# A change to a kernel

A Trainium2 kernel in raw Bass. Each change is traced through the code before it is run; then its result is given, and at the end why.

## The inputs

From the reference program:

~~~python
kernel_name = 'mk_conv_attn_hybrid_d2_conv_nchw256_r2_8e67aa'
~~~

The reference program's inputs, by name, type and shape:

~~~text
x: float32 [2, 128, 32, 32]
L0_conv_gn_weight: float32 [128]
L0_conv_gn_bias: float32 [128]
L0_conv_qkv_weight: float32 [384, 128]
L0_conv_out_weight: float32 [128, 128]
L0_conv_out_bias: float32 [128]
L1_attn_Wk: float32 [128, 128]
L1_attn_bk: float32 [128]
L1_attn_Wq: float32 [128, 128]
L1_attn_bq: float32 [128]
L1_attn_Wv: float32 [128, 128]
L1_attn_bv: float32 [128]
L1_attn_Wr: float32 [128, 128]
L1_attn_br: float32 [128]
L1_ffn_Wr: float32 [128, 8]
L1_ffn_br: float32 [8]
L1_ffn_ln_g: float32 [8, 128]
L1_ffn_ln_b: float32 [8, 128]
L1_ffn_W1: float32 [8, 128, 512]
L1_ffn_b1: float32 [8, 512]
L1_ffn_W2: float32 [8, 512, 128]
L1_ffn_b2: float32 [8, 128]
~~~

## The kernel

This version passes the check below. Parts that the changes do not touch are left out, as marked.

~~~python
import concourse.bass as bass
from concourse import mybir
from contextlib import ExitStack
from math import sqrt
def build_program(nc, x, gn_weight, gn_bias, qkv_weight, out_weight, out_bias, Wk, bk, Wq, bq, Wv, bv, Wr, br,
                  router_w, router_b, ln_g, ln_b, W1, b1, W2, b2, out):
    f32, f32r = mybir.dt.float32, mybir.dt.float32r
    i32, u32 = mybir.dt.int32, mybir.dt.uint32
    ALU, ACT, AX = mybir.AluOpType, mybir.ActivationFunctionType, mybir.AxisListType.X
    B, C, H_, W_ = x.shape
    L = H_ * W_
    P = 128
    J = L // P
    HALF = 512
# ... lines 15 to 17 left out
    QT, KT = L // P, L // P
    STEPS = 2 * KT
    SCORE_SCALE = 1.0 / sqrt(C)
    HEADS1, HK = 8, 16
    E, D, HID = W1.shape
    HC = HID // P
# ... lines 24 to 29 stand in the diff
    SPLIT = 3 * HD
    STACK = SPLIT + 2
# ... lines 32 to 39 stand in the diff
        room = [0]
        ctx.enter_context(nc.sbuf_tensor("slab", [P, 208 * 1024 - 512], mybir.dt.uint8))
        start = (base + 31) // 32 * 32
        def at(name, shape, dt, offset):
# ... lines 44 to 50 stand in the diff
            return t
        def sem(name):
            return ctx.enter_context(nc.semaphore(name))
        w1 = sb("w1", [P, E, HID])
        bias1 = sb("bias1", [P, E, HID])
        w2 = sb("w2", [P, E, HC, D])
        bias2 = sb("bias2", [P, E, D])
# ... lines 58 to 62 left out
        ident = sb("ident", [P, P])
        ones = sb("ones", [P, P])
        upper = sb("upper", [P, P])
        gmat = sb("gmat", [P, P])
# ... lines 67 to 78 stand in the diff
        wrow = attn[:, 0, :].rearrange("p (j c) -> p j c", j=8)
        gn_row, vrow = attn[0:2, 1, 0:P], attn[0:3 + 2 * E, 1, P:2 * P]
        hl_at = room[0]
        q_hi, q_lo, k_hi, k_lo = ([sb(name, [P, L], f32r), at(name + "1", [P, L], f32r, 4 * L * i)[0]]
                                  for i, name in enumerate(("q_hi", "q_lo", "k_hi", "k_lo")))
        stack_at = room[0]
        Qs = sb("Qs", [P, B, HEADS0, L], f32r)
        Ks = sb("Ks", [P, B, HEADS0, L], f32r)
        QV, o = at("QV", [P, J, 2, P], f32, hl_at)
        QT_sb, o = at("QT_sb", [P, L], f32, o)
        F, o = at("F", [P, J, P], f32, o)
        assert o <= stack_at
        EK, EKT = xn[:, 0, :], xn[:, 1, :].rearrange("p (j k) -> p j k", j=J)
        CT, M1 = xn[:, 0, 0:P], xn[:, 0, P:2 * P]
# ... lines 93 to 100 stand in the diff
        GT, o = at("GT", [P, 2, HC, P], f32, o)
        Y, o = at("Y", [P, NB, D], f32, o)
        YG, o = at("YG", [P, B, 2 * J, D], f32, o)
        OUT, o = at("OUT", [P, B, L], f32, o)
        assert o <= stack_at + 2 * B * HEADS0 * L * 4
# ... lines 106 to 109 left out
        rstd = sb("rstd", [P, 2 + 3 * B, J])
        lst = sb("lst", [P, J, 6])
        lmv = sb("lmv", [P, J, 2])
        pm = sb("pm", [P, 2, QH, 2])
# ... lines 114 to 123 stand in the diff
        lg = sb("lg", [P, J, E])
        lst2 = sb("lst2", [P, J, 4])
        top = sb("top", [P, J, 8])
        topi = sb("topi", [P, J, 8], u32)
        topf = sb("topf", [P, J, 2])
        wts = sb("wts", [P, B, J, 2])
        mask = sb("mask", [P, E, J])
        cnt_i = sb("cnt_i", [P, E], i32)
# ... lines 132 to 138 stand in the diff
        def bank(i, n=1):
            return ps[:, i * HALF:(i + n) * HALF]
        ld_x = [sem(f"ld_x{b}") for b in range(B)]
        ld_wqkv, ld_w, ld_gn, ld_vec, ld_rows = sem("ld_wqkv"), sem("ld_w"), sem("ld_gn"), sem("ld_vec"), sem("ld_rows")
        ld_w1, ld_b1, ld_w2, ld_b2 = sem("ld_w1"), sem("ld_b1"), sem("ld_w2"), sem("ld_b2")
        stack_in = [sem(f"stack_in{u}") for u in range(UNITS)]
        stack_in_pool = sem("stack_in_pool")
# ... lines 146 to 152 stand in the diff
        dve_chain, pool_chain = sem("dve_chain"), sem("pool_chain")
        ident_ready, consts_ready = sem("ident_ready"), sem("consts_ready")
        wT_ready, wT_sb = sem("wT_ready"), sem("wT_sb")
        vcol_ready, vcol_sb = sem("vcol_ready"), sem("vcol_sb")
        gn_in, gn_out = sem("gn_in"), sem("gn_out")
        var_ready, rstd_ready = sem("var_ready"), sem("rstd_ready")
        xn_ready, resid_ready = sem("xn_ready"), sem("resid_ready")
        qkv_ready, hi_ready, qk_split, v_sb = sem("qkv_ready"), sem("hi_ready"), sem("qk_split"), sem("v_sb")
        slot_ready, slot_used = sem("slot_ready"), sem("slot_used")
        mhl_ready, mrow_ready = sem("mhl_ready"), sem("mrow_ready")
        st_ready, exp_done, pv_done, o_used = sem("st_ready"), sem("exp_done"), sem("pv_done"), sem("o_used")
        proj_ready, t_sb, F_ready = sem("proj_ready"), sem("t_sb"), sem("F_ready")
        keys_ready, kneg_ready, ek_ready = sem("keys_ready"), sem("kneg_ready"), sem("ek_ready")
        qv_ready, qv_sb = sem("qv_ready"), sem("qv_sb")
        ekT_ready, ekT_sb = sem("ekT_ready"), sem("ekT_sb")
        qsub_ready, qexp_ready, qn_ready = sem("qsub_ready"), sem("qexp_ready"), sem("qn_ready")
        ctx_ready, ct_sb, m1_ready, m1_sb = sem("ctx_ready"), sem("ct_sb"), sem("m1_ready"), sem("m1_sb")
        qT_ready, qT_sb, att_ready, n2_ready = sem("qT_ready"), sem("qT_sb"), sem("att_ready"), sem("n2_ready")
        n2T_ready, n2T_sb, lg_ready = sem("n2T_ready"), sem("n2T_sb"), sem("lg_ready")
        lsub_ready, lexp_ready = sem("lsub_ready"), sem("lexp_ready")
        mask_ready, cum_ready, slots_ready, tab_ready = sem("mask_ready"), sem("cum_ready"), sem("slots_ready"), sem("tab_ready")
        x2_ready = sem("x2_ready")
        xT_ready, xT_sb, h_ready, h_sb = sem("xT_ready"), sem("xT_sb"), sem("h_ready"), sem("h_sb")
        g_ready, gT_ready, gT_sb = sem("g_ready"), sem("gT_ready"), sem("gT_sb")
        y_ready, y_sb = sem("y_ready"), sem("y_sb")
        mix_ready, outT_ready, out_sb = sem("mix_ready"), sem("outT_ready"), sem("out_sb")
        def head(u, hd):
            return 2 * (u % PAIRS) + hd
        SP_LOADS = 2
        GN_BANK = (3, 1)
        QV_BANK = ((0, 0), (2, 4))
        STRIDE = 2 * NB
        TURNS = (TILES - 5) // STRIDE
        LOOP_FROM = NT - 2 - STRIDE * TURNS
        LOOP_TO = LOOP_FROM + STRIDE * TURNS
        LAST = NT + 3
        assert LOOP_FROM - 3 >= TILES
        order = [(k, i) for k in range(2 * UNITS) for i in range(RING - 1)]
        for k in range(2 * UNITS):
            order.insert(min(RING * (k + 1) + 1, len(order)), (k, "rows"))
        assert len(order) == SLOTS
        place = {slot: g for g, slot in enumerate(order)}
        AHEAD = RING + 12
        def slots_by(s):
# ... lines 197 to 203 left out
        LAYER1_AT_TILE = {"before": "residual project tokens_stats tokens keys keys_exp query_value0 query_value1",
# ... lines 205 to 211 left out
        def expert_steps(engine, step, layer1):
            for s in range(LOOP_FROM):
                step(s, 0)
                run_parts(layer1, LAYER1_AT_TILE, s, 1)
            with engine.Fori(0, TURNS) as turn:
                for s in range(LOOP_FROM, LOOP_FROM + STRIDE):
                    step(s, turn)
            for s in range(LOOP_TO, LAST):
                step(s, 0)
        def is_tile(t):
            return 0 <= t < NT
# ... lines 223 to 229 left out
        def _(sp):
            sp.dma_start(X[:, 0, :], x[0].rearrange("c h w -> c (h w)")).then_inc(ld_x[0], 16)
            for i, v in enumerate((gn_weight, gn_bias)):
                sp.dma_start(gn_row[i:i + 1, :], v.rearrange("(a c) -> a c", a=1)).then_inc(ld_gn, 16)
            sp.dma_start(X[:, 1, :], x[1].rearrange("c h w -> c (h w)")).then_inc(ld_x[1], 16)
            for i, v in enumerate((out_bias, bk, br)):
                sp.dma_start(vrow[i:i + 1, :], v.rearrange("(a c) -> a c", a=1)).then_inc(ld_vec, 16)
            for i, v in enumerate((ln_g, ln_b)):
                sp.dma_start(vrow[3 + i * E:3 + (i + 1) * E, :], v).then_inc(ld_vec, 16)
            sp.dma_start(bqv[:, 0, :], bq.rearrange("(a c) -> a c", a=1).broadcast_to([P, P])).then_inc(ld_rows, 16)
            sp.dma_start(bqv[:, 1, :], bv.rearrange("(a c) -> a c", a=1).broadcast_to([P, P])).then_inc(ld_rows, 16)
            sp.dma_start(rb[:, :], router_b.rearrange("(a c) -> a c", a=1).broadcast_to([P, E])).then_inc(ld_rows, 16)
            sp.dma_start(rw[:, :], router_w).then_inc(ld_rows, 16)
            sp.wait_ge(consts_ready, 1)
            sp.dma_start(Ks[SPLIT:STACK, :, :, :].bitcast(f32).rearrange("s b n (t q) -> s (b n t) q", q=P),
                         ones[:, :]).then_inc(ones_in, 16)
            def stacks(u):
                b = u // PAIRS
                sp.wait_ge(hi_ready, 2 * b + 2)
                sp.wait_ge(qk_split, 2 * b + 2)
                for hd in range(2):
                    for dst, src in stack_loads(u, hd)[0:SP_LOADS if u == 0 and hd else None]:
                        sp.dma_start(dst, src).then_inc(stack_in[u], 16)
            def max_rows(u, qh):
                b, k = u // PAIRS, 2 * u + qh
                sp.wait_ge(mrow_ready, k + 1)
                for hd in range(2):
                    dst = Qs[SPLIT:STACK, b, head(u, hd), qh * HALF:(qh + 1) * HALF]
                    sp.dma_start(dst.bitcast(f32).rearrange("s (t q) -> s t q", t=QH),
# ... lines 259 to 264 left out
            for u in range(PAIRS, UNITS):
                sp.wait_ge(stack_in[u], 16 * 12)
            sp.dma_start(w1[:, :, :], W1.rearrange("e d h -> d e h")).then_inc(ld_w1, 16)
            max_rows(0, 1)
            sp.dma_start(bias1[:, :, :].rearrange("p e h -> p (e h)"),
                         b1.rearrange("(a e) h -> a (e h)", a=1).broadcast_to([P, E * HID])).then_inc(ld_b1, 16)
            max_rows(1, 0)
            for e in range(E):
                sp.dma_start(w2[:, e, :, :], W2[e].rearrange("(c p) d -> p c d", p=P)).then_inc(ld_w2, 16)
            sp.dma_start(bias2[:, :, :].rearrange("p e h -> p (e h)"),
# ... lines 275 to 305 stand in the diff
            sp.wait_ge(stored, 16 * B)
        @block.gpsimd
        def _(pool):
            chain = [0]
            def link(ins):
                chain[0] += 1
                ins.then_inc(pool_chain, 1)
                pool.wait_ge(pool_chain, chain[0])
            def select(t, pattern, base_, mult, op, fill):
                link(nc.gpsimd.affine_select(out=t, in_=t, compare_op=op, fill=fill, base=base_, pattern=pattern,
                                             channel_multiplier=mult))
            link(nc.gpsimd.memset(ident[:, :], 0.0))
            select(ident[:, :], [[-1, P]], 0, 1, ALU.not_equal, 1.0)
            nc.gpsimd.memset(minus_half[:, :], -0.5).then_inc(ident_ready, 1)
            def blocks(t, value, size):
                link(nc.gpsimd.memset(t[:, :], value))
                v = t[:, :].rearrange("p (g i) -> p g i", i=size)
                select(v, [[-size, P // size], [0, size]], 0, 1, ALU.is_ge, 0.0)
                select(v, [[size, P // size], [0, size]], size - 1, -1, ALU.is_ge, 0.0)
# ... lines 325 to 334 left out
            for dst, src in stack_loads(0, 1)[SP_LOADS:]:
                pool.dma_start(dst, src).then_inc(stack_in_pool, 16)
            pool.wait_ge(vcol_sb, 2)
            for b in range(B):
                pool.wait_ge(xn_ready, b + 1)
                nc.gpsimd.tensor_scalar(X[:, b, :], X[:, b, :], vcol[:, 2:3], None, ALU.add).then_inc(resid_ready, 1)
            blocks(bmask, 1.0, HK)
            link(nc.gpsimd.memset(upper[:, :], 1.0))
            select(upper[:, :], [[1, P]], 0, -1, ALU.is_gt, 0.0)
            nc.gpsimd.iota(iota_e[:, :], [[1, E]], base=0, channel_multiplier=0,
                           allow_small_or_imprecise_dtypes=True)
            nc.gpsimd.iota(t_iota[:, :, :], [[P, TILES], [0, E]], base=0, channel_multiplier=0,
# ... lines 347 to 361 stand in the diff
                for j in range(J):
                    between(j)
# ... lines 364 to 377 stand in the diff
            scatter(0, lambda j: rsqrt(B + 3) if j == J - 2 else None)
# ... lines 379 to 386 stand in the diff
                src = qkv_weight[n * SPLIT:(n + 1) * SPLIT, :].rearrange("(s i) c -> i s c", s=3)
                act.dma_start(wrow[n * HD:(n + 1) * HD, 0:3, :], src).then_inc(ld_wqkv, 16)
            for n, w in enumerate((out_weight, Wq, Wv, Wk, Wr)):
                act.dma_start(wrow[:, 3 + n, :], w).then_inc(ld_w, 16)
# ... lines 391 to 393 left out
            def split(b):
                act.wait_ge(qkv_ready, 3 * b + 1)
                nc.scalar.activation(q_hi[b][:, :], bank(4, 2), ACT.Copy, scale=SCORE_SCALE).then_inc(hi_ready, 1)
                act.wait_ge(qkv_ready, 3 * b + 2)
                nc.scalar.activation(k_hi[b][:, :], bank(6, 2), ACT.Copy).then_inc(hi_ready, 1)
                act.wait_ge(qkv_ready, 3 * b + 3)
                nc.scalar.activation(vT[:, b, :, :].rearrange("p t c -> p (t c)"), bank(2, 2), ACT.Copy).then_inc(v_sb, 1)
            def exps(u, step):
                s = u * STEPS + step
                act.wait_ge(st_ready, s + 1)
                if s >= 3:
                    act.wait_ge(pv_done, s - 2)
                nc.scalar.activation(probs[:, s % 3, :], bank(2 + 2 * (s % 2), 2), ACT.Exp).then_inc(exp_done, 1)
            def a_tokens(b):
                act.wait_ge(proj_ready, b + 1)
                nc.scalar.activation(t2[:, b, :, :].rearrange("p j c -> p (j c)"), bank(2 * b, 2),
                                     ACT.Copy).then_inc(t_sb, 1)
            def a_key_exp(b):
                act.wait_ge(kneg_ready, b + 1)
                nc.scalar.activation(EK, bank(0, 2), ACT.Exp, bias=kneg[:, 1:2],
                                     accum_out=ksum[:, 0:1]).then_inc(ek_ready, 1)
            def a_keyT(b):
                act.wait_ge(ekT_ready, b + 1)
                nc.scalar.activation(xn[:, 1, :], bank(0, 2), ACT.Copy).then_inc(ekT_sb, 1)
# ... lines 418 to 421 left out
            def a_queryT(b):
                act.wait_ge(qT_ready, b + 1)
                nc.scalar.activation(QT_sb[:, :], bank(0, 2), ACT.Copy).then_inc(qT_sb, 1)
            def a_tokenT(b):
                act.wait_ge(n2T_ready, b + 1)
                nc.scalar.activation(QT_sb[:, :], bank(0, 2), ACT.Copy).then_inc(n2T_sb, 1)
# ... lines 428 to 441 left out
            run_parts(layer1, LAYER1_AT_TILE, "before", 1)
            def expert_step(s, turn):
                n = s + STRIDE * turn
                if is_tile(s):
                    p = s % NB
                    act.wait_ge(h_sb, n + 1)
                    if s >= NB:
                        act.wait_ge(gT_ready, n - 2)
                    nc.scalar.activation(G[:, p, :], H1[:, p, :], ACT.Gelu).then_inc(g_ready, 1)
                if is_tile(s - 2):
# ... lines 452 to 455 left out
                    nc.scalar.activation(GT[:, p, :, :].rearrange("p c t -> p (c t)"), bank(4 + p),
                                         ACT.Copy).then_inc(gT_sb, 1)
            expert_steps(act, expert_step, layer1)
            for b in range(B):
                v = OUT[:, b, :].rearrange("c (d j) -> c d j", j=J)
                for g in range(GROUPS):
                    k = GROUPS * b + g
                    act.wait_ge(outT_ready, k + 1)
                    nc.scalar.activation(v[:, :, 2 * g:2 * g + 2],
                                         bank(k % 2)[:, 0:2 * P].rearrange("c (j d) -> c d j", j=2),
                                         ACT.Copy).then_inc(out_sb, 1)
        @block.tensor
        def _(pe):
            pe.wait_ge(ident_ready, 1)
            pe.wait_ge(ld_gn, 16 * 2)
            nc.tensor.transpose(ps[:, 2 * HALF:2 * HALF + 2], gn_row, ident[0:2, 0:2]).then_inc(vcol_ready, 1)
            pe.wait_ge(ld_wqkv, 16 * HEADS0)
            for j in range(3):
                last = nc.tensor.transpose(ps[:, j * P:(j + 1) * P], wrow[:, j, :], ident[:, :])
            last.then_inc(wT_ready, 1)
            def weight_transposes():
# ... lines 477 to 479 left out
                for j in range(5):
                    nc.tensor.transpose(ps[:, j * P:(j + 1) * P], wrow[:, 3 + j, :], ident[:, :])
                n = 3 + 2 * E
                nc.tensor.transpose(ps[:, 5 * P:5 * P + n], vrow, ident[0:n, 0:n]).then_inc(wT_ready, 1)
            def group_stats(b, i):
# ... lines 485 to 487 left out
                src = gmv[:, b, 0:1] if i == 0 else gtmp[:, b, 1:2]
                nc.tensor.matmul(bank(GN_BANK[b])[:, i:i + 1], gmat[:, :], src,
                                 start=True, stop=True).then_inc(gn_out, 1)
            def queries_keys(b):
# ... lines 492 to 494 left out
                for i, at_ in ((0, 4), (1, 6)):
                    if b:
                        pe.wait_ge(qk_split, i + 1)
                    for h in range(2):
                        last = nc.tensor.matmul(bank(at_ + h), wT[:, i, :], xn[:, b, h * HALF:(h + 1) * HALF],
                                                start=True, stop=True)
                    last.then_inc(qkv_ready, 1)
            def values_of(b):
# ... lines 503 to 506 left out
                for t in range(KT):
                    last = nc.tensor.matmul(ps[:, 2 * HALF + t * P:2 * HALF + (t + 1) * P],
                                            xn[:, b, t * P:(t + 1) * P], wT[:, 2, :], start=True, stop=True)
# ... lines 510 to 566 left out
            def t_residual(b):
# ... lines 568 to 572 left out
                for j in range(J):
                    nc.tensor.matmul(bank(2 * b, 2)[:, j * P:(j + 1) * P], X[:, b, j::J], ident[:, :],
                                     start=j % 4 == 0, stop=False)
            def t_project(b):
                pe.wait_ge(o_used, 4 * b + 4)
                for j in range(J):
                    last = nc.tensor.matmul(bank(2 * b, 2)[:, j * P:(j + 1) * P], attn[:, b, j::J], wT[:, 3, :],
                                            start=False, stop=j % 4 == 3)
                last.then_inc(proj_ready, 1)
            def t_keys(b):
# ... lines 583 to 585 left out
                for h in range(2):
                    last = nc.tensor.matmul(bank(h), wT[:, 6, :], F[:, 4 * h:4 * h + 4, :].rearrange("d j c -> d (j c)"),
                                            start=True, stop=True)
                last.then_inc(keys_ready, 1)
            def t_query_value(b, h):
# ... lines 591 to 595 left out
                for i in range(J // 2):
                    last = nc.tensor.matmul(bank(QV_BANK[b][h], 2)[:, i * 2 * P:(i + 1) * 2 * P], F[:, 4 * h + i, :],
                                            wT[:, 4:6, :].rearrange("d w k -> d (w k)"), start=True, stop=True)
                last.then_inc(qv_ready, 1)
            def t_keyT(b):
                pe.wait_ge(ek_ready, b + 1)
                pe.wait_ge(qv_sb, 2 * b + 2)
                for j in range(J):
                    last = nc.tensor.transpose(ps[:, j * P:(j + 1) * P], EK[:, j * P:(j + 1) * P], ident[:, :])
# ... lines 605 to 610 left out
            def t_fold(b):
                pe.wait_ge(ct_sb, b + 1)
                nc.tensor.matmul(ps[:, HALF:HALF + P], CT, wT[:, 7, :], start=True, stop=True).then_inc(m1_ready, 1)
            def t_queryT(b):
                pe.wait_ge(qn_ready, b + 1)
                pe.wait_ge(m1_sb, b + 1)
                for j in range(J):
                    last = nc.tensor.transpose(ps[:, j * P:(j + 1) * P], QV[:, j, 0, :], ident[:, :])
                last.then_inc(qT_ready, 1)
            def t_attend(b):
                pe.wait_ge(qT_sb, b + 1)
                for h in range(2):
                    last = nc.tensor.matmul(bank(h), M1, QT_sb[:, h * HALF:(h + 1) * HALF], start=True, stop=True)
                last.then_inc(att_ready, 1)
            def t_tokenT(b):
                pe.wait_ge(n2_ready, b + 1)
                for j in range(J):
                    last = nc.tensor.transpose(ps[:, j * P:(j + 1) * P], F[:, j, :], ident[:, :])
# ... lines 629 to 635 left out
            def t_counts(b):
                pe.wait_ge(mask_ready, b + 1)
                m = mask[:, :, :].rearrange("p e j -> p (e j)")
                nc.tensor.matmul(ps[:, HALF:HALF + E * J], upper[:, :], m, start=True, stop=True)
                nc.tensor.matmul(ps[:, HALF + E * J:HALF + 2 * E * J], ones[:, :], m, start=True,
# ... lines 641 to 674 left out
            run_parts(layer1, LAYER1_AT_TILE, "before", 1)
            def x_transpose(s, turn):
                n = s + STRIDE * turn
                pe.wait_ge(x_in[s % NB], 16 * (s // NB + 1 + STRIDE // NB * turn))
                if s == 0:
# ... lines 680 to 686 stand in the diff
                if key not in expert_of:
                    if s in (0, TILES):
                        pe.wait_ge(tab_ready, s // TILES + 1)
                    expert_of[key] = pe.value_load(tab[0:1, bass.ds(s + STRIDE * turn, 1)], min_val=0, max_val=E - 1)
                return expert_of[key]
            def expert_step(s, turn):
                n = s + STRIDE * turn
# ... lines 694 to 696 left out
                if is_tile(s):
                    e = load_expert(s, turn)
                    pe.wait_ge(xT_sb, n + 1)
                    nc.tensor.matmul(bank(2 + s % 2), XTT[:, s % NB, :], w1[:, e, :], start=True,
                                     stop=True).then_inc(h_ready, 1)
                if is_tile(s - 2):
                    pe.wait_ge(g_ready, n - 1)
                    for c in range(HC):
                        last = nc.tensor.transpose(bank(4 + s % 2)[:, c * P:(c + 1) * P],
                                                   G[:, (s - 2) % NB, c * P:(c + 1) * P], ident[:, :])
                    last.then_inc(gT_ready, 1)
                if is_tile(s + 1):
                    load_expert(s + 1, turn)
                if is_tile(s + 2):
                    x_transpose(s + 2, turn)
                if is_tile(s - 3):
                    p = (s - 3) % 2
                    e = load_expert(s - 3, turn)
                    pe.wait_ge(gT_sb, n - 2)
                    if is_tile(s + 1):
                        pe.wait_ge(xT_sb, n + 2)
                    else:
                        pe.wait_ge(y_sb, n - 4)
                    for c in range(HC):
                        last = nc.tensor.matmul(bank(6 + p)[:, 0:D], GT[:, p, c, :], w2[:, e, c, :], start=c == 0,
# ... lines 722 to 727 left out
            for b in range(B):
                for g in range(GROUPS):
                    k = GROUPS * b + g
# ... lines 731 to 733 left out
                    for j in range(2):
                        last = nc.tensor.transpose(bank(k % 2)[:, j * P:(j + 1) * P], t2[:, b, 2 * g + j, :], ident[:, :])
                    last.then_inc(outT_ready, 1)
        @block.vector
        def _(dve):
            chain = [0]
            def link(ins):
                chain[0] += 1
                ins.then_inc(dve_chain, 1)
                dve.wait_ge(dve_chain, chain[0])
            dve.wait_ge(vcol_ready, 1)
            nc.vector.tensor_copy(vcol[:, 0:2], ps[:, 2 * HALF:2 * HALF + 2]).then_inc(vcol_sb, 1)
            dve.wait_ge(vcol_sb, 1)
            gn_w, gn_b, bk_c, br_c = (vcol[:, i:i + 1] for i in (0, 1, 3, 4))
            def norm_mean(b):
                dve.wait_ge(ld_x[b], 16)
                for h in range(2):
                    last = nc.vector.bn_stats(gst[:, b, h, :], X[:, b, h * HALF:(h + 1) * HALF])
                link(last)
                nc.vector.bn_aggr(gmv[:, b, :], gst[:, b, :, :]).then_inc(gn_in, 1)
            def norm_variance(b):
                dve.wait_ge(gn_out, 2 * b + 1)
                gm, d = gtmp[:, b, 2:3], gtmp[:, b, 0:1]
                link(nc.vector.tensor_copy(gm, bank(GN_BANK[b])[:, 0:1]))
                link(nc.vector.tensor_tensor(d, gmv[:, b, 0:1], gm, ALU.subtract))
                nc.vector.scalar_tensor_tensor(gtmp[:, b, 1:2], d, d, gmv[:, b, 1:2], ALU.mult, ALU.add).then_inc(gn_in, 1)
                dve.wait_ge(gn_out, 2 * b + 2)
                nc.vector.tensor_scalar_add(ve[:, b, 0:1], bank(GN_BANK[b])[:, 1:2], EPS).then_inc(var_ready, 1)
            def norm_scale(b):
# ... lines 763 to 766 left out
                nc.vector.tensor_scalar(xn[:, b, :], X[:, b, :], sc, gtmp[:, b, 3:4], ALU.mult,
                                        ALU.subtract).then_inc(xn_ready, 1)
            def split(b, i):
                dve.wait_ge(hi_ready, 2 * b + i + 1)
                if i == 0:
                    nc.vector.scalar_tensor_tensor(q_lo[b][:, :], bank(4, 2), SCORE_SCALE, q_hi[b][:, :].bitcast(f32),
                                                   ALU.mult, ALU.subtract).then_inc(qk_split, 1)
                else:
                    nc.vector.tensor_tensor(k_lo[b][:, :], bank(6, 2), k_hi[b][:, :].bitcast(f32),
                                            ALU.subtract).then_inc(qk_split, 1)
            def max_slot(g):
                k, i = order[g]
                if i != "rows":
                    hd, t, h = i // (2 * QH), (i // 2) % QH, i % 2
                    dve.wait_ge(slot_ready, g + 1)
                    nc.vector.tensor_reduce(pm[:, hd, t, h:h + 1], bank(g % 2), AX, ALU.max).then_inc(slot_used, 1)
# ... lines 783 to 794 left out
                nc.vector.tensor_copy(mrow[:, :], ps[0:4 * QH, (g % 2) * HALF:(g % 2) * HALF + P]).then_inc(mrow_ready, 1)
                dve.wait_ge(mrow_ready, k + 1)
                dve.sem_inc(slot_used, 1)
            def normalise(u, qh):
# ... lines 799 to 803 left out
                link(nc.vector.transpose(sums[:, :], bank(6 + o % 2)[64:128, :]))
                link(nc.vector.reciprocal(rec16[:, :], sums[:, :].rearrange("p (k c) -> p k c", c=32)[:, :, 0]))
                link(nc.vector.transpose(rec[:, :].rearrange("p (k c) -> p k c", c=32),
                                         rec16[:, :].unsqueeze(2).broadcast_to([64, HALF // 32, 32])))
                nc.vector.tensor_tensor(attn[64 * pair:64 * pair + 64, b, qh * HALF:(qh + 1) * HALF],
                                        bank(6 + o % 2)[0:64, :], rec[:, :], ALU.mult).then_inc(o_used, 1)
            def norm_stats(src, i):
                for j in range(J):
                    last = nc.vector.bn_stats(lst[:, j, :], src[:, j, :])
# ... lines 813 to 817 left out
            def norm_apply(src, dst, i, done):
                dve.wait_ge(rstd_ready, i + 1)
                for j in range(J):
                    last = nc.vector.tensor_scalar(dst[:, j, :], src[:, j, :], lmv[:, j, 0:1], rstd[:, i, j:j + 1],
                                                   ALU.subtract, ALU.mult)
                last.then_inc(done, 1)
# ... lines 824 to 826 left out
            def v_tokens(b):
                norm_apply(t2[:, b, :, :], F, B + 3 * b, F_ready)
            def v_key_max(b):
                dve.wait_ge(keys_ready, b + 1)
                link(nc.vector.tensor_reduce(kneg[:, 0:1], bank(0, 2), AX, ALU.max, negate=True))
                nc.vector.tensor_scalar(kneg[:, 1:2], kneg[:, 0:1], bk_c, bk_c, ALU.subtract, ALU.add).then_inc(kneg_ready, 1)
            def v_query_value(b, h):
                dve.wait_ge(qv_ready, 2 * b + h + 1)
                nc.vector.tensor_tensor(QV[:, 4 * h:4 * h + 4, :, :].rearrange("p j w k -> p j (w k)"),
                                        bank(QV_BANK[b][h], 2).rearrange("p (j k) -> p j k", j=4),
                                        bqv[:, :, :].rearrange("p w k -> p (w k)").unsqueeze(1).broadcast_to([P, 4, 2 * P]),
                                        ALU.add).then_inc(qv_sb, 1)
            def spread_query(i):
                return qst[:, :, :, i].unsqueeze(3).broadcast_to([P, J, HEADS1, HK])
# ... lines 841 to 845 left out
            def v_queries(b):
                dve.wait_ge(qexp_ready, b + 1)
                q = QV[:, :, 0, :].rearrange("p j (h k) -> p j h k", k=HK)
                link(nc.vector.tensor_reduce(qst[:, :, :, 1], q, AX, ALU.add))
# ... lines 850 to 856 left out
            def v_fold(b):
# ... lines 858 to 860 left out
                nc.vector.tensor_scalar_mul(M1, ps[:, HALF:HALF + P], ksum[:, 1:2]).then_inc(m1_sb, 1)
            def v_attend(b):
                dve.wait_ge(att_ready, b + 1)
                t = t2[:, b, :, :].rearrange("p j c -> p (j c)")
                link(nc.vector.scalar_tensor_tensor(t, bank(0, 2), br_c, t, ALU.add, ALU.add))
            def v_stats(b):
                norm_stats(t2[:, b, :, :], B + 3 * b + 1)
            def v_norm(b):
                norm_apply(t2[:, b, :, :], F, B + 3 * b + 1, n2_ready)
            def v_stats2(b):
# ... lines 871 to 877 stand in the diff
                dve.wait_ge(lg_ready, b + 1)
                link(nc.vector.tensor_tensor(lg[:, :, :], ps[:, 0:J * E].rearrange("p (j e) -> p j e", j=J),
                                             rb[:, :].unsqueeze(1).broadcast_to([P, J, E]), ALU.add))
                link(nc.vector.tensor_reduce(lst2[:, :, 0], lg[:, :, :], AX, ALU.max))
                nc.vector.tensor_tensor(lg[:, :, :], lg[:, :, :], spread_gate(0), ALU.subtract).then_inc(lsub_ready, 1)
            def v_route(b):
                dve.wait_ge(lexp_ready, b + 1)
                link(nc.vector.tensor_reduce(lst2[:, :, 1], lg[:, :, :], AX, ALU.add))
                link(nc.vector.reciprocal(lst2[:, :, 2], lst2[:, :, 1]))
                link(nc.vector.tensor_tensor(lg[:, :, :], lg[:, :, :], spread_gate(2), ALU.mult))
                for j in range(J):
                    last = nc.vector.max(top[:, j, :], lg[:, j, :])
                link(last)
                for j in range(J):
# ... lines 892 to 897 stand in the diff
                                        lst2[:, :, 0].unsqueeze(2).broadcast_to([P, J, 2]), ALU.mult)
            def v_choose(b):
                for w in range(2):
                    last = nc.vector.tensor_tensor(hot[:, w, :, :], iota_e[:, :].unsqueeze(2).broadcast_to([P, E, J]),
                                                   topf[:, :, w].unsqueeze(1).broadcast_to([P, E, J]), ALU.is_equal)
                link(last)
                nc.vector.tensor_tensor(mask[:, :, :], hot[:, 0, :, :], hot[:, 1, :, :], ALU.add).then_inc(mask_ready, 1)
            def v_slots(b):
                dve.wait_ge(cum_ready, b + 1)
                link(nc.vector.tensor_copy(tot.rearrange("p e j -> p (e j)"), ps[:, HALF + E * J:HALF + 2 * E * J]))
                link(nc.vector.tensor_tensor_scan(incl.rearrange("p e j -> p (e j)"),
                                                  seg[:, :, :].rearrange("p e j -> p (e j)"),
                                                  tot.rearrange("p e j -> p (e j)"), 0.0, ALU.mult, ALU.add))
                nc.vector.tensor_tensor(slotv, incl, tot, ALU.subtract)
                link(nc.vector.tensor_scalar_add(cnt_i[:, :], incl[:, :, J - 1], float(P - 1)))
                link(nc.vector.tensor_scalar(cnt_i[:, :], cnt_i[:, :], 7, 7, ALU.arith_shift_right, ALU.logical_shift_left))
                link(nc.vector.tensor_copy(cnt[:, 0, :], cnt_i[:, :]))
                link(nc.vector.tensor_tensor_scan(cnt[:, 1, :], ones[:, 0:E], cnt[:, 0, :], 0.0, ALU.mult, ALU.add))
                link(nc.vector.tensor_tensor(cnt[:, 2, :], cnt[:, 1, :], cnt[:, 0, :], ALU.subtract))
                link(nc.vector.tensor_tensor(slotv, slotv,
                                             cnt[:, 2, :].unsqueeze(2).broadcast_to([P, E, J]), ALU.add))
                link(nc.vector.tensor_tensor(slotv, slotv,
                                             ps[:, HALF:HALF + E * J].rearrange("p (e j) -> p e j", e=E), ALU.add))
                for w in range(2):
                    link(nc.vector.tensor_tensor(hot[:, w, :, :], hot[:, w, :, :], slotv, ALU.mult))
# ... lines 923 to 931 stand in the diff
                      "attend": [v_attend], "stats": [v_stats],
                      "stats2": [v_stats2], "queries_scaled": [v_queries_scaled], "choose": [v_choose],
                      "norm": [v_norm], "norm2": [v_norm2], "logits": [v_gates], "route": [v_route],
                      "counts": [v_slots]}
# ... lines 936 to 958 left out
            run_parts(layer1, LAYER1_AT_TILE, "before", 1)
            expert_of = {}
            def load_expert(s, turn):
                key = (s, isinstance(turn, int))
                if key not in expert_of:
                    if s in (0, TILES):
                        dve.wait_ge(tab_ready, s // TILES + 1)
                    expert_of[key] = dve.value_load(tab[0:1, bass.ds(s + STRIDE * turn, 1)], min_val=0, max_val=E - 1)
                return expert_of[key]
            def x_copy(s, turn):
# ... lines 969 to 974 stand in the diff
                n = s + STRIDE * turn
                if s == 0:
                    x_copy(0, 0)
                    x_copy(1, 0)
                if is_tile(s):
                    e = load_expert(s, turn)
                    if is_tile(s + 2):
                        load_expert(s + 2, turn)
                    dve.wait_ge(h_ready, n + 1)
                    if s >= NB:
                        dve.wait_ge(g_ready, n - 2)
                    nc.vector.tensor_tensor(H1[:, s % NB, :], bank(2 + s % 2), bias1[:, e, :], ALU.add).then_inc(h_sb, 1)
                if is_tile(s + 2):
                    x_copy(s + 2, turn)
                if is_tile(s - 3):
                    t = s - 3
                    e = load_expert(t, turn)
                    dve.wait_ge(y_ready, n - 2)
                    if t >= NB:
                        dve.wait_ge(y_out[t % NB], 16 * (t // NB + STRIDE // NB * turn))
                    nc.vector.tensor_tensor(Y[:, t % NB, :], bank(6 + t % 2)[:, 0:D], bias2[:, e, :],
                                            ALU.add).then_inc(y_sb, 1)
            dve.wait_ge(ld_b1, 16)
            dve.wait_ge(ld_b2, 16)
# ... lines 999 to 1005 stand in the diff
                            last = nc.vector.scalar_tensor_tensor(t, YG[:, b, 2 * j + w, :], wts[:, b, j, w:w + 1], t,
                                                                  ALU.mult, ALU.add)
                        if w == 0:
                            link(last)
# ... lines 1010 to 1013 left out
_OUT = ((2, 128, 32, 32), 'float32')
def kernel(**inputs):
# ... lines 1016 to 1021 left out
    for name in _INS:
        a = _np.ascontiguousarray(inputs[name])
        arrays[f"in_{name}"] = a
        args.append(nc.dram_tensor(f"in_{name}", a.shape, _mybir.dt.from_np(a.dtype), kind="ExternalInput").ap())
    shape, dtype = _OUT
    args.append(nc.dram_tensor("out_0", shape, _mybir.dt.from_np(_np.dtype(dtype)), kind="ExternalOutput").ap())
# ... lines 1028 to 1030 left out
~~~

## The check

Each version is built for the chip and then run in the instruction-level simulator with its race detector on. The run must end, and the outputs must be finite and agree with the reference within bounds. A version can fail by a data race, a semaphore race, a deadlock, NaN or inf, wrong values, a read of memory that it has not written, or a refusal by the build. The simulator fills memory that was never written with NaN and refuses most reads of bytes that still belong to an earlier tile.

## Change 1, to the kernel above

~~~diff
--- before.py
+++ after.py
@@ -24,6 +24,7 @@
     TILES = (2 * L + E * (P - 1)) // P
     NT = B * TILES
     NB = 3
+    RW = D + 4
     EPS = 1e-5
     STORE_LAG = 9
     GROUPS = J // 2
@@ -32,8 +33,9 @@
     QH = QT // 2
     RING = 2 * 2 * QH + 1
     SLOTS = 2 * UNITS * RING
-    xs = nc.dram_tensor("expert_in", (NT * P, D), f32).ap()
-    ys = nc.dram_tensor("expert_out", (NT * P, D), f32).ap()
+    xs = nc.dram_tensor("expert_in", (NT * P, RW), f32).ap()
+    ys = nc.dram_tensor("expert_out", (TILES * P, D), f32).ap()
+    yt = nc.dram_tensor("token_out", (2 * L + 2 * TILES * P, D), f32).ap()
     ctx = ExitStack()
     with ctx:
         base = nc.sbuf_base
@@ -44,7 +46,7 @@
             size = 4
             for n in shape[1:]:
                 size *= n
-            return nc.alloc_sbuf_tensor_at(name, list(shape), dt, offset=start + offset), offset + size
+            return nc.alloc_sbuf_tensor_at(name, list(shape), dt, offset=start + offset), (offset + size + 31) // 32 * 32
         def sb(name, shape, dt=f32):
             t, end = at(name, shape, dt, room[0])
             room[0] = (end + 31) // 32 * 32
@@ -67,12 +69,13 @@
         bmask = sb("bmask", [P, P])
         iota_e = sb("iota_e", [P, E])
         seg = sb("seg", [P, E, J])
-        t_iota = sb("t_iota", [1, TILES, E])
+        t_iota = sb("t_iota", [P, TILES, E])
         minus_half = sb("minus_half", [P, J])
         X = sb("X", [P, B, L])
         xn = sb("xn", [P, B, L])
+        zeros, _ = at("zeros", [P, TILES, RW], f32, room[0])
         t2 = sb("t2", [P, B, J, P])
-        X2 = sb("X2", [P, B, J, P])
+        X2 = sb("X2", [P, B, J, RW])
         probs = sb("probs", [P, 3, 2 * HALF])
         vT = sb("vT", [P, B, KT, C])
         attn = sb("attn", [P, B, L])
@@ -93,8 +96,8 @@
         tot, incl, slotv = (xn[:, 0, 2 * P + i * E * J:2 * P + (i + 1) * E * J].rearrange("p (e j) -> p e j", e=E)
                             for i in range(3))
         hot = xn[:, 0, 4 * P:4 * P + 2 * E * J].rearrange("p (w e j) -> p w e j", w=2, e=E)
-        cmp = xn[0:1, 0, 5 * P:5 * P + TILES * E].rearrange("p (t e) -> p t e", e=E)
-        XR, o = at("XR", [P, NB, P], f32, stack_at)
+        cmp = xn[:, 0, 5 * P:5 * P + TILES * E].rearrange("p (t e) -> p t e", e=E)
+        XR, o = at("XR", [P, NB, RW], f32, stack_at)
         XTT, o = at("XTT", [P, NB, P], f32, o)
         H1, o = at("H1", [P, NB, HID], f32, o)
         G, o = at("G", [P, NB, HID], f32, o)
@@ -114,10 +117,9 @@
         negm = sb("negm", [P, 2, QH])
         mhl = sb("mhl", [P, 2, 2, QH], f32r)
         mrow = sb("mrow", [4 * QH, P], f32r)
-        rec = sb("rec", [64, HALF])
-        sums = X2[0:64, 1, J // 2:, :].rearrange("p j c -> p (j c)")
-        assert TILES * D // 2 <= (J + J // 2) * P
-        rec16 = sb("rec16", [64, HALF // 32])
+        rec_sums = sb("rec", [P, HALF])
+        rec, sums = rec_sums[0:64, :], rec_sums[64:128, :]
+        rec16 = sb("rec16", [P, HALF // 32])[64:128, :]
         kneg = sb("kneg", [P, 2])
         ksum = sb("ksum", [P, 2])
         qst = sb("qst", [P, J, HEADS1, 3])
@@ -132,7 +134,9 @@
         cnt = sb("cnt", [P, 3, E])
         slotf = sb("slotf", [P, 2, J])
         slots = sb("slots", [P, B, 2, J], u32)
-        tabf = sb("tabf", [1, TILES])
+        tabf = sb("tabf", [P, TILES])
+        etab = sb("etab", [P, TILES])
+        yidx = sb("yidx", [P, TILES], u32)
         tab = sb("tab", [1, NT], i32)
         assert start + room[0] <= nc.sbuf_usable_end
         ps = ctx.enter_context(nc.psum_tensor("ps", [P, 8 * HALF], f32))
@@ -146,7 +150,8 @@
         mrow_in = [sem(f"mrow_in{u}_{h}") for u in range(UNITS) for h in range(2)]
         ones_in, xs_zeroed = sem("ones_in"), sem("xs_zeroed")
         scattered = [sem(f"scattered{b}") for b in range(B)]
-        gathered = [[sem(f"gathered{b}_{g}") for g in range(J // 2)] for b in range(B)]
+        gathered = [sem(f"gathered{g}") for g in range(J // 2)]
+        y_loaded = [sem(f"y_loaded{g}") for g in range(J // 2)]
         x_in = [sem(f"x_in{i}") for i in range(NB)]
         y_out = [sem(f"y_out{i}") for i in range(NB)]
         stored = sem("stored")
@@ -275,31 +280,25 @@
                          b2.rearrange("(a e) h -> a (e h)", a=1).broadcast_to([P, E * D])).then_inc(ld_b2, 16)
             for k in range(3, 2 * UNITS):
                 max_rows(k // 2, k % 2)
-            def move_tiles(s, turn):
-                t = s + NB * turn
-                if is_tile(s):
-                    p = s % NB
-                    if s >= NB:
-                        sp.wait_ge(xT_ready, t - NB + 1)
-                    sp.dma_start(XR[:, p, :], xs[bass.ts(t, P), :]).then_inc(x_in[p], 16)
-                if is_tile(s - STORE_LAG):
-                    p = (s - STORE_LAG) % NB
-                    sp.wait_ge(y_sb, t - STORE_LAG + 1)
-                    sp.dma_start(ys[bass.ts(t - STORE_LAG, P), :], Y[:, p, :]).then_inc(y_out[p], 16)
-            for b in range(B):
-                sp.wait_ge(scattered[b], 16 * 2 * J)
-                first, end = (STORE_LAG, TILES) if b == 0 else (TILES, NT)
-                turns = (end - first) // NB
-                if b == 0:
-                    for s in range(first):
-                        move_tiles(s, 0)
-                with sp.Fori(0, turns) as turn:
-                    for s in range(first, first + NB):
-                        move_tiles(s, turn)
-                for s in range(first + NB * turns, end):
-                    move_tiles(s, 0)
-            for s in range(NT, NT + STORE_LAG):
-                move_tiles(s, 0)
+            def load_tile(t):
+                if t >= NB:
+                    sp.wait_ge(xT_sb, t - NB + 1)
+                sp.dma_start(XR[:, t % NB, :], xs[t * P:(t + 1) * P, :]).then_inc(x_in[t % NB], 16)
+            def store_tile(t):
+                sp.wait_ge(y_sb, t + 1)
+                sp.dma_start(ys[t * P:(t + 1) * P, :], Y[:, t % NB, :]).then_inc(y_out[t % NB], 16)
+            for t in range(NT + STORE_LAG):
+                if t % TILES == 0 and t < NT:
+                    sp.wait_ge(scattered[t // TILES], 16 * 2 * J)
+                if t < NT:
+                    load_tile(t)
+                if 0 <= t - STORE_LAG < TILES:
+                    store_tile(t - STORE_LAG)
+            for p in range(NB):
+                sp.wait_ge(y_out[p], 16 * len(range(p, NT, NB)))
+            for g in range(GROUPS):
+                src = yt[0:2 * L, :].rearrange("(p r) d -> p r d", p=P)[:, 4 * g:4 * g + 4, :]
+                sp.dma_start(YG[:, 1, 4 * g:4 * g + 4, :], src).then_inc(y_loaded[g], 16)
             for b in range(B):
                 sp.wait_ge(out_sb, GROUPS * (b + 1))
                 sp.dma_start(out[b].rearrange("c h w -> c (h w)"), OUT[:, b, :]).then_inc(stored, 16)
@@ -347,15 +346,17 @@
                            allow_small_or_imprecise_dtypes=True)
             link(nc.gpsimd.memset(seg[:, :, :], 1.0))
             nc.gpsimd.memset(seg[:, :, 0:1], 0.0).then_inc(consts_ready, 1)
-            per = TILES * D // 2
-            zeros = X2[:, :, :, :].rearrange("p b j d -> p (b j d)")[:, 0:per]
-            link(nc.gpsimd.memset(zeros, 0.0))
+            link(nc.gpsimd.memset(zeros[:, :, :], 0.0))
+            link(nc.gpsimd.iota(zeros[:, :, D], [[2, TILES]], base=2 * L, channel_multiplier=2 * TILES,
+                                allow_small_or_imprecise_dtypes=True))
             pool.wait_ge(mhl_ready, 1)
             for b in range(B):
-                v = xs[b * TILES * P:(b + 1) * TILES * P, :].rearrange("(p r) d -> p (r d)", p=P)
-                for i in range(2):
-                    pool.dma_start(v[:, i * per:(i + 1) * per], zeros).then_inc(xs_zeroed, 16)
-            pool.wait_ge(xs_zeroed, 16 * 2 * B)
+                v = xs[b * TILES * P:(b + 1) * TILES * P, :].rearrange("(p r) d -> p r d", p=P)
+                pool.dma_start(v, zeros[:, :, :]).then_inc(xs_zeroed, 16)
+            pool.wait_ge(xs_zeroed, 16 * B)
+            for b in range(B):
+                link(nc.gpsimd.iota(X2[:, b, :, D], [[2, J]], base=0, channel_multiplier=2 * J,
+                                    allow_small_or_imprecise_dtypes=True))
             def scatter(b, between):
                 pool.wait_ge(slots_ready, b + 1)
                 pool.wait_ge(x2_ready, b + 1)
@@ -364,14 +365,15 @@
                     for w in range(2):
                         pool.indirect_dma_start(xs[:, :], bass.IndirectOffsetOnAxis(ap=slots[:, b, w, j:j + 1], axis=0),
                                                 X2[:, b, j, :], None).then_inc(scattered[b], 16)
-            def gather(b):
-                for p in range(NB):
-                    pool.wait_ge(y_out[p], 16 * len(range(p, TILES * (b + 1), NB)))
-                for j in range(J):
-                    for w in range(2):
-                        pool.indirect_dma_start(YG[:, b, 2 * j + w, :], None, ys[0:(b + 1) * TILES * P, :],
-                                                bass.IndirectOffsetOnAxis(ap=slots[:, b, w, j:j + 1], axis=0)
-                                                ).then_inc(gathered[b][j // 2], 16)
+            def gather(j):
+                for w in range(2):
+                    pool.indirect_dma_start(YG[:, 0, 2 * j + w, :], None, ys[:, :],
+                                            bass.IndirectOffsetOnAxis(ap=slots[:, 0, w, j:j + 1], axis=0)
+                                            ).then_inc(gathered[j // 2], 16)
+            def send(t):
+                pool.wait_ge(y_sb, t + 1)
+                pool.indirect_dma_start(yt[:, :], bass.IndirectOffsetOnAxis(ap=yidx[:, t - TILES:t - TILES + 1], axis=0),
+                                        Y[:, t % NB, :], None).then_inc(y_out[t % NB], 16)
             rsqrt(B)
             rsqrt(B + 1)
             rsqrt(B + 2)
@@ -379,8 +381,12 @@
             rsqrt(B + 4)
             rsqrt(B + 5)
             scatter(1, lambda j: None)
-            for b in range(B):
-                gather(b)
+            for p in range(NB):
+                pool.wait_ge(y_out[p], 16 * len(range(p, TILES, NB)))
+            for i in range(TILES):
+                send(TILES + i)
+                if i % 2 == 0 and i // 2 < J:
+                    gather(i // 2)
         @block.scalar
         def _(act):
             for n in range(HEADS0):
@@ -680,7 +686,7 @@
                     pe.wait_ge(o_used, 2 * UNITS)
                 if s >= 6:
                     pe.wait_ge(y_sb, n - 5)
-                nc.tensor.transpose(bank(6 + s % 2)[:, P:2 * P], XR[:, s % NB, :], ident[:, :]).then_inc(xT_ready, 1)
+                nc.tensor.transpose(bank(6 + s % 2)[:, P:2 * P], XR[:, s % NB, 0:D], ident[:, :]).then_inc(xT_ready, 1)
             expert_of = {}
             def load_expert(s, turn):
                 key = (s, isinstance(turn, int))
@@ -871,7 +877,7 @@
                 dve.wait_ge(n2_ready, b + 1)
                 norm_stats(F, B + 3 * b + 2)
             def v_norm2(b):
-                norm_apply(F, X2[:, b, :, :], B + 3 * b + 2, x2_ready)
+                norm_apply(F, X2[:, b, :, 0:D], B + 3 * b + 2, x2_ready)
             def spread_gate(i):
                 return lst2[:, :, i].unsqueeze(2).broadcast_to([P, J, E])
             def v_gates(b):
@@ -892,6 +898,7 @@
                     last = nc.vector.max_index(topi[:, j, :], top[:, j, :], lg[:, j, :])
                 link(last)
                 nc.vector.tensor_copy(topf[:, :, :], topi[:, :, 0:2])
+                nc.vector.tensor_copy(X2[:, b, :, D + 1], topi[:, :, 0])
                 link(nc.vector.tensor_tensor(lst2[:, :, 3], top[:, :, 0], top[:, :, 1], ALU.add))
                 link(nc.vector.reciprocal(lst2[:, :, 0], lst2[:, :, 3]))
                 nc.vector.tensor_tensor(wts[:, b, :, :], top[:, :, 0:2],
@@ -923,9 +930,12 @@
                     link(nc.vector.tensor_reduce(slotf[:, w, :], hot[:, w, :, :].rearrange("p e j -> p j e"), AX, ALU.add))
                 nc.vector.tensor_scalar_add(slots[:, b, :, :], slotf[:, :, :], float(b * TILES * P)).then_inc(slots_ready, 1)
                 link(nc.vector.tensor_tensor(cmp, t_iota[:, :, :],
-                                             cnt[0:1, 1, :].unsqueeze(1).broadcast_to([1, TILES, E]), ALU.is_ge))
+                                             cnt[:, 1, :].unsqueeze(1).broadcast_to([P, TILES, E]), ALU.is_ge))
                 link(nc.vector.tensor_reduce(tabf[:, :], cmp, AX, ALU.add))
-                nc.vector.tensor_scalar_min(tab[0:1, b * TILES:(b + 1) * TILES], tabf[:, :], float(E - 1)).then_inc(tab_ready, 1)
+                if b:
+                    nc.vector.tensor_scalar_min(etab[:, :], tabf[:, :], float(E - 1))
+                nc.vector.tensor_scalar_min(tab[0:1, b * TILES:(b + 1) * TILES], tabf[0:1, :],
+                                            float(E - 1)).then_inc(tab_ready, 1)
             layer1 = {"tokens_stats": [v_project], "tokens": [v_tokens], "keys": [v_key_max],
                       "query_value0": [lambda b: v_query_value(b, 0)], "query_value1": [lambda b: v_query_value(b, 1)],
                       "keyT": [v_query_max], "queries": [v_queries], "context": [v_context], "fold": [v_fold],
@@ -969,6 +979,10 @@
                 n = s + STRIDE * turn
                 e = load_expert(s, turn)
                 dve.wait_ge(xT_ready, n + 1)
+                if s >= TILES:
+                    i = s - TILES + STRIDE * turn
+                    nc.vector.scalar_tensor_tensor(yidx[:, bass.ds(i, 1)], XR[:, s % NB, D + 1:D + 2], etab[:, bass.ds(i, 1)],
+                                                   XR[:, s % NB, D:D + 1], ALU.not_equal, ALU.add)
                 nc.vector.tensor_scalar(XTT[:, s % NB, :], bank(6 + s % 2)[:, P:2 * P], vcol[:, bass.ds(e + 5, 1)],
                                         vcol[:, bass.ds(e + (5 + E), 1)], ALU.mult, ALU.add).then_inc(xT_sb, 1)
             def expert_step(s, turn):
@@ -999,7 +1013,10 @@
             expert_steps(dve, expert_step, layer1)
             for b in range(B):
                 for g in range(GROUPS):
-                    dve.wait_ge(gathered[b][g], 16 * 4)
+                    if b == 0:
+                        dve.wait_ge(gathered[g], 16 * 4)
+                    else:
+                        dve.wait_ge(y_loaded[g], 16)
                     for w in range(2):
                         for j in (2 * g, 2 * g + 1):
                             t = t2[:, b, j, :]
~~~

### Trace

1. The diff in order.
 - RW = D + 4. xs grows to RW columns, ys shrinks to TILES tiles, and yt is new in DRAM.
 - at() rounds its end to 32 bytes.
 - t_iota goes to 128 partitions. `zeros` is a separate [P, TILES, RW] view placed at room[0] just before t2. X2 rows become RW wide.
 - cmp goes to 128 partitions and XR becomes RW wide.
 - sums moves from X2 to rows 64:128 of rec_sums, and rec16 to rows 64:128.
 - tabf widens. etab, yidx and y_loaded are new, and gathered shrinks.
 - SP loads and stores are unrolled, with waits on xT_sb. Batch 1 comes back from yt into YG[:, 1].
 - Pool zeroes xs once per batch, adds row ids, gathers batch 0 and sends batch 1 tiles.
 - PE reads XR 0:D. DVE writes X2 columns 0:D and D+1, etab and yidx. The tail waits on y_loaded for b = 1.

2. Row ids. `iota(X2[:, b, :, D], [[2, J]], channel_multiplier=2 * J)` gives 16p + 2j with J = 8. Column D+1 holds the first expert. yidx = (first != tile expert) + row, so the first choice goes to row 16p + 2j and the second to the next row. The reload `"(p r) d -> p r d"` has r = 16 and takes 4g..4g+3, that is j = 2g, 2g+1 with w = 0, 1. The tail reads 2 * j + w. These agree.

3. Could padding rows collide? Their id is 2L + 2*TILES*p + 2r, plus 0 or 1. The largest is 2L + 2*TILES*128 - 1, the last row of yt. Ids are distinct and far below 2^24. No duplicate and no overrun.

4. etab and yidx. etab is written only for b = 1, in front of the tab write with tab_ready on the same DVE queue. x_copy(TILES) calls load_expert first, which waits for tab_ready 2. cnt and t_iota are the same on every partition. yidx is written ahead of the xT_sb instruction, and send waits for the later y_sb. The bytes are ready.

5. XR reuse. Load t waits for xT_sb at t - 2, meaning tile t - 3 has been copied. DVE is a strict FIFO and its yidx instruction stands before that copy. The copy waited for xT_ready, so PE has read the slot too. This closes for t = 3, a middle trip and NT - 1.

6. Does the store lag deadlock? At SP iteration TILES + 8 the load needs tile TILES + 5 copied, which DVE does in step TILES + 3 before Y of tile TILES. That Y needs store TILES - 3, issued at iteration TILES + 6, whose load needs tile TILES + 3, copied in step TILES + 1. Pool then sees the y_out counts for all TILES tiles and sends TILES, TILES + 1 and so on. Y of TILES + 3 waits for send TILES. No cycle. Pool increments y_out only after its wait on SP's increments, so the counts do not mix.

7. Gathers. i = 0, 2, ..., 14 cover J = 8 when TILES is at least 15, which 2L/P = 16 ensures. Each gathered[g] receives 4 * 16, as waited. SP reads yt only after all y_out counts for NT tiles.

8. rec and sums. The transpose takes bank rows 64:128 to rows 64:128, the reciprocal stays there, and the last transpose goes to rows 0:64. Each is single-source and linked. Nothing is wrong. Space grows by 256 bytes for X2 and two small tables; XR adds 48 in the overlay. The total cannot be formed from the printed lines.

9. Where does `zeros` lie? `zeros, _ = at("zeros", [P, TILES, RW], f32, room[0])` does not advance room, so t2 starts at the same byte. t2 is 2*8*128*4 = 8192 bytes. With D = 128 and TILES at least 16, zeros takes at least 16*132*4 = 8448 bytes: all of t2 and the front of X2. Before the change zeros lay wholly in X2.

10. Who orders the X2 part? norm2 writes X2 after `dve.wait_ge(rstd_ready, i + 1)` for i = B + 2. Pool issues that rsqrt after `pool.wait_ge(xs_zeroed, 16 * B)`. The id iotas follow that wait too. That part is ordered.

11. Who orders the t2 part? The first writer is ACT: `act.wait_ge(proj_ready, b + 1)`, then `nc.scalar.activation(t2[:, b, :, :]...`. proj_ready follows t_project, which waits for o_used from DVE's normalise. Pool's consts_ready and resid_ready increments stand before `link(nc.gpsimd.memset(zeros[:, :, :], 0.0))`. The first semaphore Pool gives after the zeroing that a layer 1 step uses is rstd_ready of rsqrt(B), and that one follows the statistics of t2, hence follows the ACT write. It points the wrong way. mhl_ready only lets Pool start the DMA; nothing printed makes ACT wait for its end.

12. Could a left-out line close this? Lines 568-572 of t_residual are not shown. An unchanged wait for the former 16 * 2 * B on xs_zeroed could not be met by the new 16 * B. On the printed lines the DMA read of zeros, and the memset and iota before it, are unordered with the ACT write of t2[:, 0]. A long attention phase separates them in time but is no ordering. The Trainium skill's architecture page says engines synchronize only through semaphores and that unsynced access to the same memory is a real hazard.

13. Padding columns. The scatter source `X2[:, b, j, :]` covers RW = D + 4 columns. Columns D + 2 and D + 3 have no printed writer under X2, and zeros reaches only the front of batch 0. Batch 1 sends unwritten bytes through xs into XR. PE reads 0:D and DVE reads D and D + 1, so no arithmetic touches them, but the DMA does read them. This is a second exposure, met after the first t2 write.

14. Weighing. Routing, counts and slots hold. The overlay of zeros on t2 lacks an ordering edge on every schedule, and it is met at the first token write. The unwritten padding comes later, at the scatter. The forecast is a data race on t2, with some doubt because the accesses lie far apart in time and some waits are not shown.

Verdict before the run: it fails with a data race (chance of passing: 34 in 100).

### Result

The version failed with a data race.

~~~text
RaceCondition: Single-core race (core 0)
WRITE(t2_70) without proper synchronization with prior op READ(zeros_69) that updates xs_zeroed to 32, but this WRITE only waited on xs_zeroed >= 0. The prior op is SDMA packets on SWDGE queue 0 (qPoolDynamic) engines 0,1,2,3,4,5,6,7,8,9,10,11,12,13,14,15 (#5 on engine 0).
Prior Instruction I-435 :  PL DMACopy out=[dt.float32@expert_in_set+388608:[[3036, 128], [1, 3036]]] in=[dt.float32@zeros_69_set:[[3036, 128], [1, 3036]]] queue=qPoolDynamic mode=Copy oob_is_err=True cce_op=AluOpType.bypass single_packet=False ant_dge_precooked=False  update:S[xs_zeroed]+=16
Current Instruction I-830 : ACT Activation wait:S[proj_ready]>=1 out=[dt.float32@t2_70_set:[[2048, 128], [1, 1024]]] in=[dt.float32@ps_set:[[4096, 128], [1, 1024]], 0, 1, 0] func=ActivationFunctionType.Copy  update:S[t_sb]++1
~~~

## Trying a fix

Step 11 found it: I-830 is the ACT write of t2_70, I-435 the Pool DMA reading zeros_69, 3036 = 23 * 132 elements per partition, whose end is xs_zeroed 32. ACT must wait for 16 * B. Step 13's unwritten columns are filled too.

~~~diff
--- before.py
+++ after.py
@@ -356,4 +356,5 @@
             pool.wait_ge(xs_zeroed, 16 * B)
             for b in range(B):
+                link(nc.gpsimd.memset(X2[:, b, :, D + 2:RW], 0.0))
                 link(nc.gpsimd.iota(X2[:, b, :, D], [[2, J]], base=0, channel_multiplier=2 * J,
                                     allow_small_or_imprecise_dtypes=True))
@@ -412,4 +413,5 @@
                 nc.scalar.activation(probs[:, s % 3, :], bank(2 + 2 * (s % 2), 2), ACT.Exp).then_inc(exp_done, 1)
             def a_tokens(b):
+                act.wait_ge(xs_zeroed, 16 * B)
                 act.wait_ge(proj_ready, b + 1)
                 nc.scalar.activation(t2[:, b, :, :].rearrange("p j c -> p (j c)"), bank(2 * b, 2),
~~~

The wait for 32 orders both zeroing reads, and the linked memset and iota before them, ahead of every t2 write. Pool needs only mhl_ready 1 to issue them, so no cycle appears. The new memset follows the xs_zeroed wait and precedes the scatters. No space or count changes. The remaining risk is a later fault in the yt path or in left-out lines, which weighs less than the two closed exposures. Chance of passing: 81 in 100.

The patched version stopped with an error in the simulator.

~~~text
RuntimeError: Attempt to update semaphore #141 y_out2 in software dma but it must start at 0 and instead its value is 112
~~~

### A second try, on top of the first

The first fault is gone: the run now passes the t2 write and reaches a fault which that one hid. The message names y_out2 at 112 = 16 * 7. SP's stores of tiles 2, 5, ..., 20, seven tiles of slot 2, made that count. Then `send` for tile 23, also slot 2, is Pool's first software DMA on y_out[2], and a semaphore must stand at 0 there. The change set it off with `.then_inc(y_out[t % NB], 16)` in `send`; slots 0 and 1 would follow at 128. Step 6 asked only whether the counts mix. The sends need semaphores of their own, and both waiters must follow: DVE's reuse of Y, which needs the stored count and then the sent count, and SP's wait before reading yt. Pool's wait for SP's stores stays on y_out.

~~~diff
--- before.py
+++ after.py
@@ -155,4 +155,6 @@
         x_in = [sem(f"x_in{i}") for i in range(NB)]
         y_out = [sem(f"y_out{i}") for i in range(NB)]
+        y_sent = [sem(f"y_sent{i}") for i in range(NB)]
+        STORED = [len(range(p, TILES, NB)) for p in range(NB)]
         stored = sem("stored")
         dve_chain, pool_chain = sem("dve_chain"), sem("pool_chain")
@@ -296,5 +298,5 @@
                     store_tile(t - STORE_LAG)
             for p in range(NB):
-                sp.wait_ge(y_out[p], 16 * len(range(p, NT, NB)))
+                sp.wait_ge(y_sent[p], 16 * (len(range(p, NT, NB)) - STORED[p]))
             for g in range(GROUPS):
                 src = yt[0:2 * L, :].rearrange("(p r) d -> p r d", p=P)[:, 4 * g:4 * g + 4, :]
@@ -375,5 +377,5 @@
                 pool.wait_ge(y_sb, t + 1)
                 pool.indirect_dma_start(yt[:, :], bass.IndirectOffsetOnAxis(ap=yidx[:, t - TILES:t - TILES + 1], axis=0),
-                                        Y[:, t % NB, :], None).then_inc(y_out[t % NB], 16)
+                                        Y[:, t % NB, :], None).then_inc(y_sent[t % NB], 16)
             rsqrt(B)
             rsqrt(B + 1)
@@ -1007,6 +1009,9 @@
                     e = load_expert(t, turn)
                     dve.wait_ge(y_ready, n - 2)
-                    if t >= NB:
-                        dve.wait_ge(y_out[t % NB], 16 * (t // NB + STRIDE // NB * turn))
+                    if t >= TILES:
+                        dve.wait_ge(y_out[t % NB], 16 * STORED[t % NB])
+                        dve.wait_ge(y_sent[t % NB], 16 * (t // NB - STORED[t % NB] + STRIDE // NB * turn))
+                    elif t >= NB:
+                        dve.wait_ge(y_out[t % NB], 16 * (t // NB))
                     nc.vector.tensor_tensor(Y[:, t % NB, :], bank(6 + t % 2)[:, 0:D], bias2[:, e, :],
                                             ALU.add).then_inc(y_sb, 1)
~~~

Stored counts are 8, 8 and 7. At t = 23, 24, 25 the sent count needed is 0 beyond the stores; at 26 it is 1, and each trip adds 2. SP waits for 8, 7 and 8 sends, 23 in all. Every send still follows its Y, so no cycle appears. Three more semaphores, a left-out use of y_out, and the yt reload, which has not yet run, are the risks; the arithmetic weighs more. Chance of passing: 80 in 100.

The patched version passed the check.

The run confirms both cures together; the patched version was not run on a chip. No part of the change is given up. The X2 `memset` was never tested alone, and the waits repeated for batch 1 and on y_out from tile 26 add no order.

Try 1's "Pool needs only mhl_ready 1" is false: `vcol_sb` and `xn_ready` waits precede, and some of Pool's earlier lines are left out, so that no cycle appears rests on the run. "No space or count changes" misses two more pool_chain increments. Try 2's "Step 6 asked only" ignores that step's deadlock question.

## Why change 1 failed

The first rule, that engines are ordered only through semaphores, is on the Trainium skill's architecture page. In the passing kernel `zeros` lay wholly inside `X2`, whose layer 1 writer follows `rstd_ready` from an `rsqrt` that Pool issues after its own wait for the zeroing.

A chip has the same hazard: a late DMA would put token data into padding rows and their row ids. The long attention phase makes this unlikely, and it was not run.

The second rule is on the skill's DMA page: a DMA semaphore is dedicated, and must be 0 at its first DMA use. Before the change SP alone issued the DMAs that raise `y_out`, and Pool only waited on it. The message asks for 0 at the first software DMA, even though SP's DMAs had begun on `y_out` at 0. An ordering between SP's increments and Pool's does not meet that demand, because the earlier count still stands in the semaphore.

The trace in hindsight. The forecast was right. Steps 9 to 11 decided it, and they hold. Step 12 rested on the left-out lines of `t_residual`, and the message settles that doubt. It names the DMA read, not the `memset` or `iota` that step 12 also took in.

Step 13's unwritten columns D + 2 and D + 3 are filled in the patched version; whether they would have failed was not run. Step 6 was right that the `y_out` increments are ordered, but it did not ask whether Pool's software DMA may start on a semaphore that SP had already raised. The run after the first try stopped there, and the patched version splits off `y_sent`.

To carry over. When a scratch view moves onto another tensor's bytes while a DMA still reads it, compute its size in bytes, list every tensor beneath it, and find for each one's first writer a wait chain that includes the DMA's completion semaphore. When DMAs move to Pool's software DMA, give them a semaphore of their own that starts at 0, and move its waiters with them.
